# A change to a kernel

A Trainium2 kernel in raw Bass. Each change is traced through the code before it is run; then its result is given, and at the end why.

## The inputs

The reference program's inputs, by name, type and shape:

~~~text
x: float32 [16, 128, 128]
ctx_1024: float32 [16, 128, 128]
L0_attn_Wq: float32 [128, 128]
L0_attn_Wk: float32 [128, 128]
L0_attn_Wv: float32 [128, 128]
L0_xattn_Wq: float32 [128, 128]
L0_xattn_bq: float32 [128]
L0_xattn_Wk: float32 [128, 128]
L0_xattn_bk: float32 [128]
L0_xattn_Wv: float32 [128, 128]
L0_xattn_bv: float32 [128]
L0_xattn_Wo: float32 [128, 128]
L0_xattn_bo: float32 [128]
L0_ffn_router_w: float32 [8, 128]
L0_ffn_expert_weights: float32 [8, 128, 128]
~~~

## The kernel

This version passes the check below. Parts that the changes do not touch are left out, as marked.

~~~python
from contextlib import ExitStack
import numpy as np
import concourse.bass as bass
from concourse import mybir
from concourse.alu_op_type import AluOpType as ALU
ACT = mybir.ActivationFunctionType
AX = mybir.AxisListType
F32 = mybir.dt.float32
BF16 = mybir.dt.bfloat16
B, N, C = 16, 128, 128
H, D = 16, 8
E = 8
GB = 4
NG = B // GB
TW = GB * N
HALF = H // 2
TERMS = 6
SLOTS = 8
ROWS = TERMS * D
SHIFT_ROWS = slice(ROWS, ROWS + 4)
SELF, CROSS, FFN = "self", "cross", "ffn"
LINKS = 14
EPS = 1e-5
class Step:
    def __init__(self, i, c, per=4):
        self.i, self.c, self.per = i, c, per
    def __add__(self, k):
        return Step(self.i, self.c + k, self.per)
    def count(self, per=1, more=0):
        static = per * self.c + more
        return static if self.i is None else self.i * (per * self.per) + static
    def turn(self, per=1, more=0):
        static = per * (self.c // 4) + more
        return static if self.i is None else self.i * per + static
    def slot(self, n):
        return self.c % n
def build(nc, x, ctx_in, wq1, wk1, wv1, wq2, bq2, wk2, bk2, wv2, bv2, wo2, bo2, router, experts,
          ident, order, rotate, cosines, sines, out):
    with ExitStack() as stack:
        def sb(name, shape, dt=F32):
            return stack.enter_context(nc.sbuf_tensor(name, shape, dt))
        def sem(name):
            return stack.enter_context(nc.semaphore(name))
        ps01 = stack.enter_context(nc.psum_tensor("ps01", [128, 2, 512], F32))
        ps23 = stack.enter_context(nc.psum_tensor("ps23", [128, 2, 512], F32))
        ps4 = stack.enter_context(nc.psum_tensor("ps4", [128, 512], F32))
        ps5 = stack.enter_context(nc.psum_tensor("ps5", [128, 512], F32))
        ps6 = stack.enter_context(nc.psum_tensor("ps6", [128, 512], F32))
        ps7 = stack.enter_context(nc.psum_tensor("ps7", [128, 512], F32))
# ... lines 50 to 61 left out
        zero_rows = sb("zero_rows", [128, B * N], BF16)
        minus_ones = sb("minus_ones", [2, 4 * HALF * N], BF16)
        before = sb("before", [128, E, E])
        minus_half = sb("minus_half", [128, B])
# ... lines 66 to 69 left out
        mean, rstd = sb("mean", [128, B]), sb("rstd", [128, B])
        ln_a, ln_b, ln_c, ln_d, ln_e, ln_f = (sb(f"ln_{n}", [128, B]) for n in "abcdef")
# ... lines 72 to 74 left out
        rope_a = [sb(f"rope_a{o}", [128, TW]) for o in range(2)]
        rope_b = [sb(f"rope_b{o}", [128, TW]) for o in range(2)]
        full = [sb(f"full{o}", [128, TW]) for o in range(2)]
        rest = [sb(f"rest{o}", [128, TW]) for o in range(2)]
        part = [sb(f"part{o}", [128, 3, TW], BF16) for o in range(2)]
        vall = sb("vall", [128, B, C])
        qst = [sb(f"qst{q}", [128, HALF, N], BF16) for q in range(4)]
        kst = sb("kst", [128, 4, 2, HALF, N], BF16)
# ... lines 83 to 97 left out
        xe = [sb(f"xe{q}", [128, N]) for q in range(2)]
        acc = [[sb(f"acc{q}{h}", [128, C]) for h in range(2)] for q in range(2)]
        result = sb("result", [128, B, C])
        scratch = [nc.dram_tensor(f"scratch{o}", [NG, 2, SLOTS, 64, TW], BF16).ap() for o in range(2)]
        const_in, weights_in, x_in, ctx_in_done, experts_in = (
            sem(n) for n in ("const_in", "weights_in", "x_in", "ctx_in_done", "experts_in"))
        pool_const, dve_const, kst_zero, w_ps, w_sb, fill_out = (
# ... lines 105 to 107 left out
        rstd_done = {k: sem(f"rstd_done_{k}") for k in (SELF, CROSS, FFN)}
        PROJECT = ("xh_done",
# ... lines 110 to 112 left out
                   "q_read", "k_read",
                   "q_full", "k_full",
                   "part1", "rest", "part2", "part3",
                   "v_sb",
                   "q_out", "k_out")
        ATTEND = ("s_ps", "max_done",
                  "shift_hi", "shift_done", "shift_ps", "shift_sb",
                  "r_ps", "exp_done",
# ... lines 121 to 123 left out
                  "att_ps", "att_sb", "y_ps", "bias_done",
                  "hid_done", "stat_done")
        S = {(ph, n): sem(f"{ph}_{n}") for ph in (SELF, CROSS) for n in PROJECT + ATTEND}
        stack_in = {(ph, q): sem(f"{ph}_stack_in{q}") for ph in (SELF, CROSS) for q in range(4)}
        shift_in = {(ph, q): sem(f"{ph}_shift_in{q}") for ph in (SELF, CROSS) for q in range(4)}
        (f_xh, f_xps, f_xsb, f_logits, f_logits_read, f_exp, f_link, f_gate,
         f_xe, f_y, f_acc, f_result, f_out) = (
            sem(f"ffn_{n}") for n in ("xh", "x_ps", "x_sb", "logits", "logits_read", "exp", "link", "gate",
                                      "xe", "y", "acc", "result", "out"))
        def need(eng, s, value):
            if not (isinstance(value, int) and value <= 0):
                eng.wait_ge(s, value)
        def groups(eng, body):
            body(Step(None, 0, 1))
            with eng.Fori(1, NG) as i:
                body(Step(i, 0, 1))
        def steps(eng, body):
            for c in range(-2, GB):
                body(Step(None, c))
            with eng.Fori(1, NG - 1) as i:
                for c in range(GB):
                    body(Step(i, c))
            for c in range(B - GB, B + 4):
                body(Step(None, c))
        def tiles(eng, front, expert):
            front(Step(None, 0, 1))
            front(Step(None, 1, 1))
            for c in range(GB):
                expert(Step(None, c))
            with eng.Fori(1, NG - 1) as i:
                front(Step(i, 1, 1))
                for c in range(GB):
                    expert(Step(i, c))
            for c in range(B - GB, B):
                expert(Step(None, c))
        def live(b):
            return b.i is not None or 0 <= b.c < B
        def of_group(t, g):
            return t[:, bass.ds(g.count(GB), GB)]
        def batches(ap):
            return ap.rearrange("p (b n) -> p b n", b=GB)
        block = stack.enter_context(nc.Block())
        @block.sync
        def _(sp):
            for dst, src in ((ident_s, ident), (order_s, order), (rotate_s, rotate), (cos_s, cosines), (sin_s, sines)):
                sp.dma_start(dst[:, :], src).then_inc(const_in, 16)
            for n, w in enumerate((wq1, wk1, wv1, wq2, wk2, wv2, wo2)):
                sp.dma_start(raw[:, n, :], w).then_inc(weights_in, 16)
            for n, v in enumerate((bq2, bk2)):
                sp.dma_start(bqk_raw[:, n:n + 1], v.rearrange("(c a) -> c a", a=1)).then_inc(weights_in, 16)
            for n, v in enumerate((bv2, bo2)):
                sp.dma_start(brow[:, n, :], v.rearrange("(a c) -> a c", a=1)).then_inc(weights_in, 16)
            sp.dma_start(router_raw[:, :], router).then_inc(weights_in, 16)
            sp.dma_start(context[:, :, :], ctx_in.rearrange("b n c -> n b c")).then_inc(ctx_in_done, 16)
            sp.dma_start(experts_s[:, :, :], experts.rearrange("e h o -> h e o")).then_inc(experts_in, 16)
            sp.wait_ge(pool_const, 1)
            for a in range(2):
                sp.dma_start(scratch[0][:, a, TERMS:SLOTS].rearrange("g t c n -> (t c) g n"),
                             zero_rows[:, :].rearrange("c (g n) -> c g n", g=NG)).then_inc(fill_out, 16)
            sp.wait_ge(kst_zero, 1)
            for a in range(2):
                sp.dma_start(kst[ROWS + 2 * a:ROWS + 2 * a + 2, :, a, :, :].rearrange("r q p n -> r q (p n)"),
                             minus_ones[:, :].rearrange("r (q c) -> r q c", q=4)).then_inc(fill_out, 16)
            def store_parts(ph, g):
                for o, stored in enumerate(("q_out", "k_out")):
                    sp.wait_ge(S[ph, "part2"], g.count(2, o + 1))
                    sp.wait_ge(S[ph, "part3"], g.count(2, o + 1))
                    for n, (first, count) in enumerate(((0, 3), (3, 2), (5, 1))):
                        src = part[0][:, 0:count, :] if o == 0 else part[1][:, n:n + 1, :].broadcast_to([128, count, TW])
                        for a in range(2):
                            dst = scratch[o][g.count(1), a, first:first + count].rearrange("t c n -> c t n")
                            sp.dma_start(dst, src[64 * a:64 * a + 64, :, :]).then_inc(S[ph, stored], 16)
            def attend(ph):
                def load(b):
                    q = b.slot(4)
                    src = scratch[0][b.turn()].rearrange("a t (d p) (b n) -> (a t d) p b n", d=D, b=GB)
                    sp.dma_start(qst[q][:, :, :], src[:, :, q, :]).then_inc(stack_in[ph, q], 16)
                    for a in range(2):
                        src = scratch[1][b.turn(), a, 0:TERMS].rearrange("t (d p) (b n) -> (t d) p b n", d=D, b=GB)
                        sp.dma_start(kst[64 * a:64 * a + ROWS, q, a, :, :], src[:, :, q, :]).then_inc(stack_in[ph, q], 16)
                sp.wait_ge(S[ph, "q_out"], 16 * TERMS * NG)
                sp.wait_ge(S[ph, "k_out"], 16 * TERMS * NG)
                if ph == SELF:
                    sp.wait_ge(fill_out, 16 * 4)
                for c in range(4):
                    load(Step(None, c))
                def step(t):
                    b = t + 1
                    if live(b):
                        sp.wait_ge(S[ph, "shift_sb"], b.count(1, 1))
                        sp.dma_start(qst[b.slot(4)][SHIFT_ROWS, :, :], shift_t[b.slot(2)][:, :]).then_inc(
                            shift_in[ph, b.slot(4)], 16)
                    if live(t) and live(t + 4):
                        sp.wait_ge(S[ph, "r_ps"], t.count(2, 2))
                        load(t + 4)
                steps(sp, step)
            for ph in (SELF, CROSS):
                groups(sp, lambda g: store_parts(ph, g))
                attend(ph)
            for g in range(NG):
                own = slice(GB * g, GB * (g + 1))
                sp.wait_ge(f_result, GB * (g + 1))
                sp.dma_start(out[own].rearrange("b n c -> n b c"), result[:, own, :]).then_inc(f_out, 16)
            sp.wait_ge(f_out, 16 * NG)
        @block.tensor
        def _(pe):
# ... lines 230 to 239 left out
            pe.matmul(ps4[:, 128:384], ones_row[:, :], brow[:, :, :].rearrange("a b c -> a (b c)"),
                      start=True, stop=True).then_inc(w_ps, 1)
            pe.wait_ge(w_sb, 1)
            def project(ph, g):
                pe.wait_ge(S[ph, "xh_done"], g.count(1, 1))
                need(pe, S[ph, "x_sb"], g.count(1))
                for j in range(GB):
                    last = pe.transpose(ps5[:, N * j:N * j + N], xh[:, j, :], ident_s[:, :])
                    if ph == CROSS:
                        last = pe.transpose(ps6[:, N * j:N * j + N], cg[:, j, :], ident_s[:, :])
                last.then_inc(S[ph, "x_ps"], 1)
                w_q, w_k, w_v = (Q1, K1, V1) if ph == SELF else (Q2, K2, V2)
                src = xt if ph == SELF else ct
                pe.wait_ge(S[ph, "x_sb"], g.count(1, 1))
                need(pe, S[ph, "q_read"], g.count(1))
                last = pe.matmul(ps01[:, 0], wt[:, w_q, :], xt[:, :], start=True, stop=True)
                if ph == SELF:
                    last = pe.matmul(ps01[:, 1], wt[:, RQ1, :], xt[:, :], start=True, stop=True)
                last.then_inc(S[ph, "proj"], 1)
                need(pe, S[ph, "k_read"], g.count(1))
                last = pe.matmul(ps23[:, 0], wt[:, w_k, :], src[:, :], start=True, stop=True)
                if ph == SELF:
                    last = pe.matmul(ps23[:, 1], wt[:, RK1, :], src[:, :], start=True, stop=True)
                last.then_inc(S[ph, "proj"], 1)
                need(pe, S[ph, "v_sb"], g.count(1))
                for j in range(GB):
                    last = pe.matmul(ps4[:, C * j:C * j + C], src[:, N * j:N * j + N], wt[:, w_v, :], start=True, stop=True)
                last.then_inc(S[ph, "proj"], 1)
            def attend(ph):
                def scores(b, u):
                    q = b.slot(4)
                    if u == 0:
                        pe.wait_ge(stack_in[ph, q], b.turn(48, 48))
                    need(pe, S[ph, "max_done"], b.count(2, u))
                    for p in range(4 * u, 4 * u + 4):
                        for a in range(2):
                            last = pe.matmul(ps01[:, a, N * (p % 4):N * (p % 4) + N], qst[q][:, p, :], kst[:, q, a, p, :],
                                             start=True, stop=True)
                    last.then_inc(S[ph, "s_ps"], 1)
                def shifted(b, u):
                    q = b.slot(4)
                    if u == 0:
                        pe.wait_ge(shift_in[ph, q], b.turn(16, 16))
                    need(pe, S[ph, "exp_done"], b.count(2, u))
                    for p in range(4 * u, 4 * u + 4):
                        for a in range(2):
                            last = pe.matmul(ps23[:, a, N * (p % 4):N * (p % 4) + N], kst[:, q, a, p, :], qst[q][:, p, :],
                                             start=True, stop=True)
                    last.then_inc(S[ph, "r_ps"], 1)
# ... lines 289 to 301 left out
                def step(t):
# ... lines 303 to 333 left out
                    if ph == CROSS and live(b):
                        pe.wait_ge(S[ph, "att_sb"], b.count(1, 1))
                        pe.matmul(ps7[:, N:N + C], att_t[b.slot(2)][:, :], wt[:, O2, :], start=True,
                                  stop=True).then_inc(S[ph, "y_ps"], 1)
                    if live(t + -1):
                        weigh(t + -1, 1)
                steps(pe, step)
            for ph in (SELF, CROSS):
                groups(pe, lambda g: project(ph, g))
                attend(ph)
            def front(g):
                pe.wait_ge(f_xh, g.count(1, 1))
                need(pe, f_xsb, g.count(1))
                for j in range(GB):
                    last = pe.transpose(ps5[:, N * j:N * j + N], xh[:, j, :], ident_s[:, :])
                last.then_inc(f_xps, 1)
                pe.wait_ge(f_xsb, g.count(1, 1))
                need(pe, f_logits_read, g.count(1))
                for j in range(GB):
                    last = pe.matmul(ps6[:, E * j:E * j + E], xt[:, N * j:N * j + N], router_t[:, :], start=True, stop=True)
                last.then_inc(f_logits, 1)
            def expert(b):
                y = (ps01, ps23)[b.slot(2)]
                pe.wait_ge(f_xe, b.count(1, 1))
                need(pe, f_acc, b.count(8, -8))
                for h in range(2):
                    last = pe.matmul(y[:, h], xe[b.slot(2)][:, :],
                                     experts_s[:, 4 * h:4 * h + 4, :].rearrange("h e o -> h (e o)"), start=True, stop=True)
                last.then_inc(f_y, 1)
# ... lines 363 to 365 left out
        def _(act):
            act.dma_start(hid[:, :, :], x.rearrange("b n c -> n b c")).then_inc(x_in, 16)
            act.wait_ge(w_ps, 1)
            for n in range(2):
                nc.scalar.copy(wt[:, 4 * n:4 * n + 4, :].rearrange("i n o -> i (n o)"), ps01[:, n])
            nc.scalar.copy(wt[:, 8, :], ps23[:, 0, 0:128])
            nc.scalar.copy(bqk[:, :], ps4[:, 0:2])
            nc.scalar.copy(router_t[:, :], ps4[:, 8:8 + E])
            nc.scalar.copy(bvo[:, :, :].rearrange("n a c -> n (a c)"), ps4[:, 128:384]).then_inc(w_sb, 1)
            act.wait_ge(w_sb, 1)
            def project(ph, g):
                act.wait_ge(S[ph, "x_ps"], g.count(1, 1))
                need(act, S[ph, "proj"], g.count(3))
                last = nc.scalar.copy(xt[:, :], ps5[:, :])
                if ph == CROSS:
                    last = nc.scalar.copy(ct[:, :], ps6[:, :])
                last.then_inc(S[ph, "x_sb"], 1)
                for o, (read, whole, stored) in enumerate((("q_read", "q_full", "q_out"), ("k_read", "k_full", "k_out"))):
                    if ph == CROSS:
                        act.wait_ge(S[ph, "proj"], g.count(3, o + 1))
                        need(act, S[ph, "rest"], g.count(2, o - 1))
                        nc.scalar.activation(full[o][:, :], (ps01, ps23)[o][:, 0], ACT.Identity,
                                             bias=bqk[:, o:o + 1]).then_inc(S[ph, read], 1)
                        act.wait_ge(S[ph, read], g.count(1, 1))
                    else:
                        act.wait_ge(S[ph, whole], g.count(1, 1))
                    need(act, S[ph, stored], g.count(16 * TERMS))
                    nc.scalar.copy(part[o][:, 0, :], full[o][:, :]).then_inc(S[ph, "part1"], 1)
                if ph == SELF:
                    act.wait_ge(S[ph, "proj"], g.count(3, 3))
                    nc.scalar.copy(of_group(vall, g), batches(ps4[:, :])).then_inc(S[ph, "v_sb"], 1)
                for o in range(2):
                    act.wait_ge(S[ph, "rest"], g.count(2, o + 1))
                    nc.scalar.copy(part[o][:, 1, :], rest[o][:, :]).then_inc(S[ph, "part2"], 1)
            def attend(ph):
                def exponentials(b, u):
                    act.wait_ge(S[ph, "r_ps"], b.count(2, u + 1))
                    if u == 0:
                        need(act, S[ph, "pv"], b.count(1, -1))
                    nc.scalar.activation(probs[b.slot(2)][:, u, :, :, :].rearrange("m a p n -> m (a p n)"),
                                         ps23[:, :, :].rearrange("m a n -> m (a n)"), ACT.Exp,
                                         scale=D ** -0.5).then_inc(S[ph, "exp_done"], 1)
                def step(t):
                    if live(t):
                        exponentials(t, 0)
                    b = t + 1
                    if live(b):
                        act.wait_ge(S[ph, "shift_ps"], b.count(1, 1))
                        old = b + -2
                        if live(old):
                            act.wait_ge(shift_in[ph, old.slot(4)], old.turn(16, 16))
                        nc.scalar.copy(shift_t[b.slot(2)][:, :], ps5[0:4 * HALF, 0:N // 2].bitcast(BF16)).then_inc(
                            S[ph, "shift_sb"], 1)
                    b = t + -3
                    if ph == CROSS and live(b):
                        act.wait_ge(S[ph, "att_ps"], b.count(1, 1))
                        need(act, S[ph, "y_ps"], b.count(1, -1))
                        nc.scalar.copy(att_t[b.slot(2)][:, :], ps7[:, 0:N]).then_inc(S[ph, "att_sb"], 1)
                    if live(t):
                        exponentials(t, 1)
                    b = t + -1
                    if live(b):
                        act.wait_ge(S[ph, "pv"], b.count(1, 1))
                        need(act, S[ph, "ot_ps"], b.count(1, -1))
                        nc.scalar.copy(ot[b.slot(2)][:, :, :].rearrange("c r n -> c (r n)"), ps4[:, 0:2 * N]).then_inc(
                            S[ph, "ot_sb"], 1)
                steps(act, step)
            for ph in (SELF, CROSS):
                groups(act, lambda g: project(ph, g))
                attend(ph)
            def front(g):
                act.wait_ge(f_xps, g.count(1, 1))
                need(act, f_logits, g.count(1))
                nc.scalar.copy(xt[:, :], ps5[:, :])
                nc.scalar.copy(of_group(xt_all, g), batches(ps5[:, :])).then_inc(f_xsb, 1)
                act.wait_ge(f_logits_read, g.count(1, 1))
                nc.scalar.activation(g_p[:, :, :], g_l[:, :, :], ACT.Exp).then_inc(f_exp, 1)
            def expert(b):
                act.wait_ge(f_xsb, b.turn(1, 1))
                need(act, f_y, b.count(1, -1))
                nc.scalar.copy(xe[b.slot(2)][:, :], xt_all[:, b.count(), :]).then_inc(f_xe, 1)
            tiles(act, front, expert)
        @block.vector
        def _(dve):
# ... lines 450 to 456 left out
            def layernorm(done, k):
                ln = ln_step[k]
                dve.wait_ge(done, B)
                nc.vector.tensor_tensor(ln_a[:, :], stats[:, :, 1], stats[:, :, 4], ALU.add).then_inc(ln, 1)
                nc.vector.tensor_tensor(ln_b[:, :], stats[:, :, 1], stats[:, :, 4], ALU.subtract).then_inc(ln, 1)
                nc.vector.tensor_tensor(ln_c[:, :], stats[:, :, 2], stats[:, :, 5], ALU.add).then_inc(ln, 1)
                dve.wait_ge(ln, 3)
                nc.vector.tensor_scalar(mean[:, :], ln_a[:, :], 0.5, None, ALU.mult).then_inc(ln, 1)
                nc.vector.scalar_tensor_tensor(ln_d[:, :], ln_b[:, :], 0.25, ln_b[:, :], ALU.mult, ALU.mult).then_inc(ln, 1)
                dve.wait_ge(ln, 5)
                nc.vector.scalar_tensor_tensor(ln_e[:, :], ln_c[:, :], 1.0 / C, ln_d[:, :], ALU.mult, ALU.add).then_inc(ln, 1)
                dve.wait_ge(ln, 6)
                nc.vector.tensor_scalar(ln_f[:, :], ln_e[:, :], EPS, None, ALU.add).then_inc(ln, 1)
                dve.wait_ge(rstd_done[k], 1)
            def normalise(g, last_read, done):
                need(dve, last_read, g.count(1))
                for j in range(GB):
                    b = g.count(GB, j)
                    last = nc.vector.tensor_scalar(xh[:, j, :], hid[:, b, :], mean[:, bass.ds(b, 1)], rstd[:, bass.ds(b, 1)],
                                                   ALU.subtract, ALU.mult)
                if done is not None:
                    last.then_inc(done, 1)
            def project(ph, g):
                if ph == CROSS:
                    normalise(g, S[ph, "x_ps"], None)
                    nc.vector.tensor_copy(cg[:, :, :], of_group(context, g)).then_inc(S[ph, "xh_done"], 1)
                    dve.wait_ge(S[ph, "proj"], g.count(3, 3))
                    nc.vector.tensor_tensor(of_group(vall, g), batches(ps4[:, :]), bvo[:, 0:1, :].broadcast_to([128, GB, C]),
                                            ALU.add).then_inc(S[ph, "v_sb"], 1)
                    return
                normalise(g, S[ph, "x_ps"], S[ph, "xh_done"])
                cos_g = cos_s[:, :].unsqueeze(1).broadcast_to([128, GB, N])
                sin_g = sin_s[:, :].unsqueeze(1).broadcast_to([128, GB, N])
                for o, (ps, read, whole) in enumerate(((ps01, "q_read", "q_full"), (ps23, "k_read", "k_full"))):
                    dve.wait_ge(S[ph, "proj"], g.count(3, o + 1))
                    need(dve, S[ph, whole], g.count(1))
                    nc.vector.tensor_tensor(batches(rope_a[o][:, :]), batches(ps[:, 0]), cos_g, ALU.mult)
                    nc.vector.tensor_tensor(batches(rope_b[o][:, :]), batches(ps[:, 1]), sin_g, ALU.mult).then_inc(S[ph, read], 1)
                    if o == 0:
                        dve.wait_ge(S[ph, read], g.count(1, 1))
                        need(dve, S[ph, "rest"], g.count(2, -1))
                        nc.vector.tensor_tensor(full[0][:, :], rope_a[0][:, :], rope_b[0][:, :], ALU.add).then_inc(S[ph, whole], 1)
            def attend(ph):
                def maxima(b, u):
                    dve.wait_ge(S[ph, "s_ps"], b.count(2, u + 1))
                    if u == 0:
                        need(dve, S[ph, "shift_done"], b.count(1, -1))
                    nc.vector.tensor_reduce(smax[b.slot(2)][:, :, 4 * u:4 * u + 4],
                                            ps01[:, :, :].rearrange("n a (p m) -> n a p m", p=4), AX.X,
                                            ALU.max).then_inc(S[ph, "max_done"], 1)
                def step(t):
                    if live(t + 2):
                        maxima(t + 2, 0)
                    b = t + -2
                    if live(b):
                        q = b.slot(2)
                        heads = ps6[:, 0:2 * N].rearrange("n (h e) -> n h e", h=H)
                        dve.wait_ge(S[ph, "ot_ps"], b.count(1, 1))
                        nc.vector.reciprocal(rsum[q][:, :].unsqueeze(2), heads[:, :, D:D + 1]).then_inc(S[ph, "rsum_done"], 1)
                        dve.wait_ge(S[ph, "rsum_done"], b.count(1, 1))
                        need(dve, S[ph, "hid_done" if ph == SELF else "att_ps"], b.count(1, -1))
                        nc.vector.tensor_tensor(att[q][:, :, :], heads[:, :, 0:D],
                                                rsum[q][:, :].unsqueeze(2).broadcast_to([128, H, D]),
                                                ALU.mult).then_inc(S[ph, "att_done"], 1)
                    if live(t + 2):
                        maxima(t + 2, 1)
                    b = t + -3
                    if ph == CROSS and live(b):
                        dve.wait_ge(S[ph, "y_ps"], b.count(1, 1))
                        dve.wait_ge(S[ph, "bias_done"], b.count(1, 1))
                        nc.vector.tensor_tensor(hid[:, b.count(), :], ps7[:, N:N + C], hid[:, b.count(), :],
                                                ALU.add).then_inc(S[ph, "hid_done"], 1)
                    b = t + (-3 if ph == SELF else -4)
                    if live(b):
                        dve.wait_ge(S[ph, "hid_done"], b.count(1, 1))
                        nc.vector.bn_stats(stats[:, b.count(), :], hid[:, b.count(), :]).then_inc(S[ph, "stat_done"], 1)
                steps(dve, step)
            layernorm(x_stats, SELF)
            groups(dve, lambda g: project(SELF, g))
            attend(SELF)
            layernorm(S[SELF, "stat_done"], CROSS)
            dve.wait_ge(ctx_in_done, 16)
            groups(dve, lambda g: project(CROSS, g))
            attend(CROSS)
            layernorm(S[CROSS, "stat_done"], FFN)
            dve.wait_ge(pool_const, 3)
            def front(g):
                links = []
                def link(ins):
                    links.append(ins)
                    ins.then_inc(f_link, 1)
                    dve.wait_ge(f_link, g.count(LINKS, len(links)))
                logits = ps6[:, 0:GB * E].rearrange("n (b e) -> n b e", b=GB)
                per_tile = lambda k: g_s[:, k, :].unsqueeze(2).broadcast_to([128, GB, E])
                other = g_q[:, :, :].unsqueeze(2).broadcast_to([128, GB, E, E])
                mine = g_q[:, :, :].unsqueeze(3).broadcast_to([128, GB, E, E])
                normalise(g, f_xps, f_xh)
                dve.wait_ge(f_logits, g.count(1, 1))
                link(nc.vector.tensor_reduce(g_s[:, 0, :], logits, AX.X, ALU.max))
                nc.vector.tensor_tensor(g_l[:, :, :], logits, per_tile(0), ALU.subtract).then_inc(f_logits_read, 1)
                dve.wait_ge(f_exp, g.count(1, 1))
                link(nc.vector.tensor_reduce(g_s[:, 1, :], g_p[:, :, :], AX.X, ALU.add))
                link(nc.vector.reciprocal(g_s[:, 2, :], g_s[:, 1, :]))
                link(nc.vector.tensor_tensor(g_q[:, :, :], g_p[:, :, :], per_tile(2), ALU.mult))
                nc.vector.tensor_tensor(g_gt[:, :, :, :], other, mine, ALU.is_gt)
                link(nc.vector.tensor_tensor(g_eq[:, :, :, :], other, mine, ALU.is_equal))
                link(nc.vector.tensor_tensor(g_lo[:, :, :, :], g_eq[:, :, :, :],
                                             before[:, :, :].unsqueeze(1).broadcast_to([128, GB, E, E]), ALU.mult))
                link(nc.vector.tensor_tensor(g_eq[:, :, :, :], g_gt[:, :, :, :], g_lo[:, :, :, :], ALU.add))
                link(nc.vector.tensor_reduce(g_r[:, :, :], g_eq[:, :, :, :], AX.X, ALU.add))
                link(nc.vector.scalar_tensor_tensor(g_w[:, :, :], g_r[:, :, :], 1.5, g_q[:, :, :], ALU.is_lt, ALU.mult))
                link(nc.vector.tensor_reduce(g_s[:, 3, :], g_w[:, :, :], AX.X, ALU.add))
                link(nc.vector.tensor_scalar(g_s[:, 4, :], g_s[:, 3, :], 1e-6, None, ALU.add))
                link(nc.vector.reciprocal(g_s[:, 5, :], g_s[:, 4, :]))
                link(nc.vector.tensor_tensor(of_group(gate, g), g_w[:, :, :], per_tile(5), ALU.mult))
                link(nc.vector.tensor_tensor(g_r[:, :, :], of_group(gate, g), g_q[:, :, :], ALU.mult))
                nc.vector.tensor_reduce(of_group(gbias, g), g_r[:, :, :], AX.X, ALU.add).then_inc(f_gate, 1)
                assert len(links) == LINKS
# ... lines 575 to 594 left out
        def _(pool):
            nc.gpsimd.memset(zeros[:, :], 0.0)
            nc.gpsimd.memset(minus_ones[:, :], -1.0)
            nc.gpsimd.memset(zero_rows[:, :], 0.0).then_inc(pool_const, 1)
            nc.gpsimd.memset(minus_half[:, :], -0.5)
            for q in range(2):
                nc.gpsimd.memset(vpad[q][:, :, :, :], 0.0)
            nc.gpsimd.memset(before[:, :, :], 0.0).then_inc(pool_const, 1)
            pool.wait_ge(pool_const, 2)
            for q in range(2):
                for s in range(2):
# ... lines 606 to 608 left out
            last.then_inc(pool_const, 1)
            pool.wait_ge(pool_const, 3)
            def root(k):
                pool.wait_ge(ln_step[k], 7)
                nc.gpsimd.tensor_tensor(rstd[:, :], ln_f[:, :], minus_half[:, :], ALU.pow).then_inc(rstd_done[k], 1)
            def project(ph, g):
                def less_first(o):
                    pool.wait_ge(S[ph, "part1"], g.count(2, o + 1))
                    need(pool, S[ph, "part2"], g.count(2, o - 1))
                    nc.gpsimd.tensor_tensor(rest[o][:, :], full[o][:, :], part[o][:, 0, :], ALU.subtract).then_inc(S[ph, "rest"], 1)
                less_first(0)
                if ph == SELF:
                    pool.wait_ge(S[ph, "k_read"], g.count(1, 1))
                    nc.gpsimd.tensor_tensor(full[1][:, :], rope_a[1][:, :], rope_b[1][:, :], ALU.add).then_inc(S[ph, "k_full"], 1)
                less_first(1)
                for o in range(2):
                    pool.wait_ge(S[ph, "part2"], g.count(2, o + 1))
                    pool.wait_ge(S[ph, "rest"], g.count(2, o + 1))
                    nc.gpsimd.tensor_tensor(part[o][:, 2, :], rest[o][:, :], part[o][:, 1, :], ALU.subtract).then_inc(S[ph, "part3"], 1)
            def attend(ph):
                pool.wait_ge(S[ph, "v_sb"], NG)
                pool.wait_ge(S[ph, "xh_done"], NG)
                def step(t):
                    b = t
                    if live(b):
                        need(pool, S[ph, "pv"], b.count(1, -1))
                        values = vall[:, b.count(), :].rearrange("m (j s d) -> m j s d", s=2, d=D)
                        for s in range(2):
                            last = nc.gpsimd.tensor_tensor(vpad[b.slot(2)][:, :, s, 2 * D * s:2 * D * s + D], values[:, :, s, :],
                                                           zeros[:, :].rearrange("n (j d) -> n j d", j=HALF), ALU.add)
                        last.then_inc(S[ph, "vpad_done"], 1)
                    b = t + -2
                    if live(b):
                        row = hid[:, b.count(), :]
                        if ph == SELF:
                            pool.wait_ge(S[ph, "att_done"], b.count(1, 1))
                            nc.gpsimd.tensor_tensor(row, att[b.slot(2)][:, :, :].rearrange("n h d -> n (h d)"), row,
                                                    ALU.add).then_inc(S[ph, "hid_done"], 1)
                        else:
                            nc.gpsimd.tensor_tensor(row, bvo[:, 1, :], row, ALU.add).then_inc(S[ph, "bias_done"], 1)
                    b = t + 2
                    if live(b):
                        q = b.slot(2)
                        pool.wait_ge(S[ph, "max_done"], b.count(2, 2))
                        need(pool, S[ph, "shift_ps"], b.count(1, -1))
                        nc.gpsimd.tensor_tensor(shift[q][:, :, 0, :], smax[q][:, :, :],
                                                zeros[:, 0:H].rearrange("n (a p) -> n a p", a=2), ALU.add).then_inc(S[ph, "shift_hi"], 1)
                        pool.wait_ge(S[ph, "shift_hi"], b.count(1, 1))
                        nc.gpsimd.tensor_tensor(shift[q][:, :, 1, :], smax[q][:, :, :], shift[q][:, :, 0, :],
                                                ALU.subtract).then_inc(S[ph, "shift_done"], 1)
                steps(pool, step)
            for ph in (SELF, CROSS):
                root(ph)
                groups(pool, lambda g: project(ph, g))
                attend(ph)
            root(FFN)
            def expert(b):
                pool.wait_ge(f_acc, b.count(8, 8))
                nc.gpsimd.tensor_tensor(result[:, b.count(), :], acc[b.slot(2)][0][:, :], acc[b.slot(2)][1][:, :],
                                        ALU.add).then_inc(f_result, 1)
            tiles(pool, lambda g: None, expert)
NAMES = ["x", "ctx_1024", "L0_attn_Wq", "L0_attn_Wk", "L0_attn_Wv", "L0_xattn_Wq", "L0_xattn_bq", "L0_xattn_Wk",
# ... lines 671 to 690 left out
def kernel(**inputs):
# ... lines 692 to 695 left out
    for name, a in [(n, np.ascontiguousarray(inputs[n])) for n in NAMES] + list(shape_constants().items()):
        arrays[f"in_{name}"] = a
        args.append(nc.dram_tensor(f"in_{name}", a.shape, mybir.dt.from_np(a.dtype), kind="ExternalInput").ap())
    args.append(nc.dram_tensor("out", (B, N, C), F32, kind="ExternalOutput").ap())
# ... lines 700 to 703 left out
~~~

## The check

Each version is built for the chip and then run in the instruction-level simulator with its race detector on. The run must end, and the outputs must be finite and agree with the reference within bounds. A version can fail by a data race, a semaphore race, a deadlock, NaN or inf, wrong values, a read of memory that it has not written, or a refusal by the build. The simulator fills memory that was never written with NaN and refuses most reads of bytes that still belong to an earlier tile. The race detector takes semaphore waits and drains, with what follows from them, as order. Queue order serves between TensorE's matmuls and transposes, except in the row-tile case below; on another engine it does not order a compute instruction's write after an earlier compute instruction's read, whatever the distance. It also counts as data races, when nothing orders them, two engines on one PSUM bank and 32-partition quadrant, reads included; two matmuls from different row tiles of one tiling mode into one bank and quadrant; and two Pool instructions in which different Q7 cores both read or both write the same 16 partitions, the cores being counted from each operand's start partition. A wait on an engine's compute instruction covers its earlier compute instructions. Most reads of SBUF or PSUM bytes last written under another tensor's name are refused, padding included.

## Change 1, to the kernel above

~~~diff
--- before.py
+++ after.py
@@ -18,6 +18,7 @@
 SLOTS = 8
 ROWS = TERMS * D
 SHIFT_ROWS = slice(ROWS, ROWS + 4)
+STORED = B * N // 2
 SELF, CROSS, FFN = "self", "cross", "ffn"
 LINKS = 14
 EPS = 1e-5
@@ -76,7 +77,7 @@
         rope_b = [sb(f"rope_b{o}", [128, TW]) for o in range(2)]
         full = [sb(f"full{o}", [128, TW]) for o in range(2)]
         rest = [sb(f"rest{o}", [128, TW]) for o in range(2)]
-        part = [sb(f"part{o}", [128, 3, TW], BF16) for o in range(2)]
+        part = [sb(f"part{o}", [128, 3, B * N], BF16) for o in range(2)]
         vall = sb("vall", [128, B, C])
         qst = [sb(f"qst{q}", [128, HALF, N], BF16) for q in range(4)]
         kst = sb("kst", [128, 4, 2, HALF, N], BF16)
@@ -98,7 +99,7 @@
         xe = [sb(f"xe{q}", [128, N]) for q in range(2)]
         acc = [[sb(f"acc{q}{h}", [128, C]) for h in range(2)] for q in range(2)]
         result = sb("result", [128, B, C])
-        scratch = [nc.dram_tensor(f"scratch{o}", [NG, 2, SLOTS, 64, TW], BF16).ap() for o in range(2)]
+        scratch = [nc.dram_tensor(f"scratch{o}", [2, SLOTS, 64, B * N], BF16).ap() for o in range(2)]
         const_in, weights_in, x_in, ctx_in_done, experts_in = (
             sem(n) for n in ("const_in", "weights_in", "x_in", "ctx_in_done", "experts_in"))
         pool_const, dve_const, kst_zero, w_ps, w_sb, fill_out = (
@@ -113,8 +114,7 @@
                    "q_read", "k_read",
                    "q_full", "k_full",
                    "part1", "rest", "part2", "part3",
-                   "v_sb",
-                   "q_out", "k_out")
+                   "v_sb")
         ATTEND = ("s_ps", "max_done",
                   "shift_hi", "shift_done", "shift_ps", "shift_sb",
                   "r_ps", "exp_done",
@@ -124,6 +124,7 @@
                   "att_ps", "att_sb", "y_ps", "bias_done",
                   "hid_done", "stat_done")
         S = {(ph, n): sem(f"{ph}_{n}") for ph in (SELF, CROSS) for n in PROJECT + ATTEND}
+        parts_out = {(ph, r): sem(f"{ph}_parts_out{r}") for ph in (SELF, CROSS) for r in range(2)}
         stack_in = {(ph, q): sem(f"{ph}_stack_in{q}") for ph in (SELF, CROSS) for q in range(4)}
         shift_in = {(ph, q): sem(f"{ph}_shift_in{q}") for ph in (SELF, CROSS) for q in range(4)}
         (f_xh, f_xps, f_xsb, f_logits, f_logits_read, f_exp, f_link, f_gate,
@@ -134,9 +135,10 @@
             if not (isinstance(value, int) and value <= 0):
                 eng.wait_ge(s, value)
         def groups(eng, body):
-            body(Step(None, 0, 1))
-            with eng.Fori(1, NG) as i:
-                body(Step(i, 0, 1))
+            body(Step(None, 0, 1), True)
+            with eng.Fori(1, NG - 1) as i:
+                body(Step(i, 0, 1), True)
+            body(Step(None, NG - 1, 1), False)
         def steps(eng, body):
             for c in range(-2, GB):
                 body(Step(None, c))
@@ -162,6 +164,8 @@
             return t[:, bass.ds(g.count(GB), GB)]
         def batches(ap):
             return ap.rearrange("p (b n) -> p b n", b=GB)
+        def part_of(o, n, g):
+            return part[o][:, n, bass.ds(g.count(TW), TW)]
         block = stack.enter_context(nc.Block())
         @block.sync
         def _(sp):
@@ -178,35 +182,38 @@
             sp.dma_start(experts_s[:, :, :], experts.rearrange("e h o -> h e o")).then_inc(experts_in, 16)
             sp.wait_ge(pool_const, 1)
             for a in range(2):
-                sp.dma_start(scratch[0][:, a, TERMS:SLOTS].rearrange("g t c n -> (t c) g n"),
-                             zero_rows[:, :].rearrange("c (g n) -> c g n", g=NG)).then_inc(fill_out, 16)
+                sp.dma_start(scratch[0][a, TERMS:SLOTS].rearrange("t c n -> (t c) n"), zero_rows[:, :]).then_inc(fill_out, 16)
             sp.wait_ge(kst_zero, 1)
             for a in range(2):
                 sp.dma_start(kst[ROWS + 2 * a:ROWS + 2 * a + 2, :, a, :, :].rearrange("r q p n -> r q (p n)"),
                              minus_ones[:, :].rearrange("r (q c) -> r q c", q=4)).then_inc(fill_out, 16)
-            def store_parts(ph, g):
-                for o, stored in enumerate(("q_out", "k_out")):
-                    sp.wait_ge(S[ph, "part2"], g.count(2, o + 1))
-                    sp.wait_ge(S[ph, "part3"], g.count(2, o + 1))
+            def store_parts(ph, r):
+                tokens = slice(r * STORED, (r + 1) * STORED)
+                for o in range(2):
+                    sp.wait_ge(S[ph, "part2"], NG * r + NG - 1 + o)
+                    sp.wait_ge(S[ph, "part3"], NG * r + NG - 1 + o)
                     for n, (first, count) in enumerate(((0, 3), (3, 2), (5, 1))):
-                        src = part[0][:, 0:count, :] if o == 0 else part[1][:, n:n + 1, :].broadcast_to([128, count, TW])
+                        src = part[0][:, 0:count, tokens] if o == 0 else part[1][:, n:n + 1, tokens].broadcast_to(
+                            [128, count, STORED])
                         for a in range(2):
-                            dst = scratch[o][g.count(1), a, first:first + count].rearrange("t c n -> c t n")
-                            sp.dma_start(dst, src[64 * a:64 * a + 64, :, :]).then_inc(S[ph, stored], 16)
+                            sp.dma_start(scratch[o][a, first:first + count, :, tokens].rearrange("t c n -> c t n"),
+                                         src[64 * a:64 * a + 64]).then_inc(parts_out[ph, r], 16)
             def attend(ph):
                 def load(b):
                     q = b.slot(4)
-                    src = scratch[0][b.turn()].rearrange("a t (d p) (b n) -> (a t d) p b n", d=D, b=GB)
-                    sp.dma_start(qst[q][:, :, :], src[:, :, q, :]).then_inc(stack_in[ph, q], 16)
+                    token = bass.ds(b.count(N), N)
+                    sp.dma_start(qst[q][:, :, :], scratch[0].rearrange("a t (d p) n -> (a t d) p n", d=D)[:, :, token]).then_inc(
+                        stack_in[ph, q], 16)
                     for a in range(2):
-                        src = scratch[1][b.turn(), a, 0:TERMS].rearrange("t (d p) (b n) -> (t d) p b n", d=D, b=GB)
-                        sp.dma_start(kst[64 * a:64 * a + ROWS, q, a, :, :], src[:, :, q, :]).then_inc(stack_in[ph, q], 16)
-                sp.wait_ge(S[ph, "q_out"], 16 * TERMS * NG)
-                sp.wait_ge(S[ph, "k_out"], 16 * TERMS * NG)
+                        src = scratch[1][a, 0:TERMS].rearrange("t (d p) n -> (t d) p n", d=D)
+                        sp.dma_start(kst[64 * a:64 * a + ROWS, q, a, :, :], src[:, :, token]).then_inc(stack_in[ph, q], 16)
+                sp.wait_ge(parts_out[ph, 0], 16 * 4 * 3)
                 if ph == SELF:
                     sp.wait_ge(fill_out, 16 * 4)
                 for c in range(4):
                     load(Step(None, c))
+                store_parts(ph, 1)
+                sp.wait_ge(parts_out[ph, 1], 16 * 4 * 3)
                 def step(t):
                     b = t + 1
                     if live(b):
@@ -218,7 +225,7 @@
                         load(t + 4)
                 steps(sp, step)
             for ph in (SELF, CROSS):
-                groups(sp, lambda g: store_parts(ph, g))
+                store_parts(ph, 0)
                 attend(ph)
             for g in range(NG):
                 own = slice(GB * g, GB * (g + 1))
@@ -240,7 +247,7 @@
             pe.matmul(ps4[:, 128:384], ones_row[:, :], brow[:, :, :].rearrange("a b c -> a (b c)"),
                       start=True, stop=True).then_inc(w_ps, 1)
             pe.wait_ge(w_sb, 1)
-            def project(ph, g):
+            def turn(ph, g):
                 pe.wait_ge(S[ph, "xh_done"], g.count(1, 1))
                 need(pe, S[ph, "x_sb"], g.count(1))
                 for j in range(GB):
@@ -248,6 +255,7 @@
                     if ph == CROSS:
                         last = pe.transpose(ps6[:, N * j:N * j + N], cg[:, j, :], ident_s[:, :])
                 last.then_inc(S[ph, "x_ps"], 1)
+            def project(ph, g, more):
                 w_q, w_k, w_v = (Q1, K1, V1) if ph == SELF else (Q2, K2, V2)
                 src = xt if ph == SELF else ct
                 pe.wait_ge(S[ph, "x_sb"], g.count(1, 1))
@@ -265,6 +273,8 @@
                 for j in range(GB):
                     last = pe.matmul(ps4[:, C * j:C * j + C], src[:, N * j:N * j + N], wt[:, w_v, :], start=True, stop=True)
                 last.then_inc(S[ph, "proj"], 1)
+                if more:
+                    turn(ph, g + 1)
             def attend(ph):
                 def scores(b, u):
                     q = b.slot(4)
@@ -339,7 +349,8 @@
                         weigh(t + -1, 1)
                 steps(pe, step)
             for ph in (SELF, CROSS):
-                groups(pe, lambda g: project(ph, g))
+                turn(ph, Step(None, 0, 1))
+                groups(pe, lambda g, more: project(ph, g, more))
                 attend(ph)
             def front(g):
                 pe.wait_ge(f_xh, g.count(1, 1))
@@ -373,14 +384,15 @@
             nc.scalar.copy(router_t[:, :], ps4[:, 8:8 + E])
             nc.scalar.copy(bvo[:, :, :].rearrange("n a c -> n (a c)"), ps4[:, 128:384]).then_inc(w_sb, 1)
             act.wait_ge(w_sb, 1)
-            def project(ph, g):
+            def copy_inputs(ph, g):
                 act.wait_ge(S[ph, "x_ps"], g.count(1, 1))
                 need(act, S[ph, "proj"], g.count(3))
                 last = nc.scalar.copy(xt[:, :], ps5[:, :])
                 if ph == CROSS:
                     last = nc.scalar.copy(ct[:, :], ps6[:, :])
                 last.then_inc(S[ph, "x_sb"], 1)
-                for o, (read, whole, stored) in enumerate((("q_read", "q_full", "q_out"), ("k_read", "k_full", "k_out"))):
+            def project(ph, g, more):
+                for o, (read, whole) in enumerate((("q_read", "q_full"), ("k_read", "k_full"))):
                     if ph == CROSS:
                         act.wait_ge(S[ph, "proj"], g.count(3, o + 1))
                         need(act, S[ph, "rest"], g.count(2, o - 1))
@@ -389,14 +401,17 @@
                         act.wait_ge(S[ph, read], g.count(1, 1))
                     else:
                         act.wait_ge(S[ph, whole], g.count(1, 1))
-                    need(act, S[ph, stored], g.count(16 * TERMS))
-                    nc.scalar.copy(part[o][:, 0, :], full[o][:, :]).then_inc(S[ph, "part1"], 1)
-                if ph == SELF:
-                    act.wait_ge(S[ph, "proj"], g.count(3, 3))
-                    nc.scalar.copy(of_group(vall, g), batches(ps4[:, :])).then_inc(S[ph, "v_sb"], 1)
+                    nc.scalar.copy(part_of(o, 0, g), full[o][:, :]).then_inc(S[ph, "part1"], 1)
+                    if ph == SELF and o == 0:
+                        act.wait_ge(S[ph, "proj"], g.count(3, 3))
+                        nc.scalar.copy(of_group(vall, g), batches(ps4[:, :])).then_inc(S[ph, "v_sb"], 1)
+                        if more:
+                            copy_inputs(ph, g + 1)
+                if ph == CROSS and more:
+                    copy_inputs(ph, g + 1)
                 for o in range(2):
                     act.wait_ge(S[ph, "rest"], g.count(2, o + 1))
-                    nc.scalar.copy(part[o][:, 1, :], rest[o][:, :]).then_inc(S[ph, "part2"], 1)
+                    nc.scalar.copy(part_of(o, 1, g), rest[o][:, :]).then_inc(S[ph, "part2"], 1)
             def attend(ph):
                 def exponentials(b, u):
                     act.wait_ge(S[ph, "r_ps"], b.count(2, u + 1))
@@ -431,7 +446,8 @@
                             S[ph, "ot_sb"], 1)
                 steps(act, step)
             for ph in (SELF, CROSS):
-                groups(act, lambda g: project(ph, g))
+                copy_inputs(ph, Step(None, 0, 1))
+                groups(act, lambda g, more: project(ph, g, more))
                 attend(ph)
             def front(g):
                 act.wait_ge(f_xps, g.count(1, 1))
@@ -467,8 +483,8 @@
                 nc.vector.scalar_tensor_tensor(ln_e[:, :], ln_c[:, :], 1.0 / C, ln_d[:, :], ALU.mult, ALU.add).then_inc(ln, 1)
                 dve.wait_ge(ln, 6)
                 nc.vector.tensor_scalar(ln_f[:, :], ln_e[:, :], EPS, None, ALU.add).then_inc(ln, 1)
-                dve.wait_ge(rstd_done[k], 1)
-            def normalise(g, last_read, done):
+            def normalise(g, k, last_read, done):
+                dve.wait_ge(rstd_done[k], g.count(1, 1))
                 need(dve, last_read, g.count(1))
                 for j in range(GB):
                     b = g.count(GB, j)
@@ -476,15 +492,18 @@
                                                    ALU.subtract, ALU.mult)
                 if done is not None:
                     last.then_inc(done, 1)
-            def project(ph, g):
+            def inputs(ph, g):
+                normalise(g, ph, S[ph, "x_ps"], S[ph, "xh_done"] if ph == SELF else None)
                 if ph == CROSS:
-                    normalise(g, S[ph, "x_ps"], None)
                     nc.vector.tensor_copy(cg[:, :, :], of_group(context, g)).then_inc(S[ph, "xh_done"], 1)
+            def project(ph, g, more):
+                if more:
+                    inputs(ph, g + 1)
+                if ph == CROSS:
                     dve.wait_ge(S[ph, "proj"], g.count(3, 3))
                     nc.vector.tensor_tensor(of_group(vall, g), batches(ps4[:, :]), bvo[:, 0:1, :].broadcast_to([128, GB, C]),
                                             ALU.add).then_inc(S[ph, "v_sb"], 1)
                     return
-                normalise(g, S[ph, "x_ps"], S[ph, "xh_done"])
                 cos_g = cos_s[:, :].unsqueeze(1).broadcast_to([128, GB, N])
                 sin_g = sin_s[:, :].unsqueeze(1).broadcast_to([128, GB, N])
                 for o, (ps, read, whole) in enumerate(((ps01, "q_read", "q_full"), (ps23, "k_read", "k_full"))):
@@ -492,10 +511,9 @@
                     need(dve, S[ph, whole], g.count(1))
                     nc.vector.tensor_tensor(batches(rope_a[o][:, :]), batches(ps[:, 0]), cos_g, ALU.mult)
                     nc.vector.tensor_tensor(batches(rope_b[o][:, :]), batches(ps[:, 1]), sin_g, ALU.mult).then_inc(S[ph, read], 1)
-                    if o == 0:
-                        dve.wait_ge(S[ph, read], g.count(1, 1))
-                        need(dve, S[ph, "rest"], g.count(2, -1))
-                        nc.vector.tensor_tensor(full[0][:, :], rope_a[0][:, :], rope_b[0][:, :], ALU.add).then_inc(S[ph, whole], 1)
+                    dve.wait_ge(S[ph, read], g.count(1, 1))
+                    need(dve, S[ph, "rest"], g.count(2, o - 1))
+                    nc.vector.tensor_tensor(full[o][:, :], rope_a[o][:, :], rope_b[o][:, :], ALU.add).then_inc(S[ph, whole], 1)
             def attend(ph):
                 def maxima(b, u):
                     dve.wait_ge(S[ph, "s_ps"], b.count(2, u + 1))
@@ -532,11 +550,13 @@
                         nc.vector.bn_stats(stats[:, b.count(), :], hid[:, b.count(), :]).then_inc(S[ph, "stat_done"], 1)
                 steps(dve, step)
             layernorm(x_stats, SELF)
-            groups(dve, lambda g: project(SELF, g))
+            inputs(SELF, Step(None, 0, 1))
+            groups(dve, lambda g, more: project(SELF, g, more))
             attend(SELF)
             layernorm(S[SELF, "stat_done"], CROSS)
             dve.wait_ge(ctx_in_done, 16)
-            groups(dve, lambda g: project(CROSS, g))
+            inputs(CROSS, Step(None, 0, 1))
+            groups(dve, lambda g, more: project(CROSS, g, more))
             attend(CROSS)
             layernorm(S[CROSS, "stat_done"], FFN)
             dve.wait_ge(pool_const, 3)
@@ -550,7 +570,7 @@
                 per_tile = lambda k: g_s[:, k, :].unsqueeze(2).broadcast_to([128, GB, E])
                 other = g_q[:, :, :].unsqueeze(2).broadcast_to([128, GB, E, E])
                 mine = g_q[:, :, :].unsqueeze(3).broadcast_to([128, GB, E, E])
-                normalise(g, f_xps, f_xh)
+                normalise(g, FFN, f_xps, f_xh)
                 dve.wait_ge(f_logits, g.count(1, 1))
                 link(nc.vector.tensor_reduce(g_s[:, 0, :], logits, AX.X, ALU.max))
                 nc.vector.tensor_tensor(g_l[:, :, :], logits, per_tile(0), ALU.subtract).then_inc(f_logits_read, 1)
@@ -610,21 +630,19 @@
             pool.wait_ge(pool_const, 3)
             def root(k):
                 pool.wait_ge(ln_step[k], 7)
-                nc.gpsimd.tensor_tensor(rstd[:, :], ln_f[:, :], minus_half[:, :], ALU.pow).then_inc(rstd_done[k], 1)
+                for g in range(NG):
+                    own = slice(GB * g, GB * (g + 1))
+                    nc.gpsimd.tensor_tensor(rstd[:, own], ln_f[:, own], minus_half[:, own], ALU.pow).then_inc(rstd_done[k], 1)
             def project(ph, g):
-                def less_first(o):
+                for o in range(2):
                     pool.wait_ge(S[ph, "part1"], g.count(2, o + 1))
                     need(pool, S[ph, "part2"], g.count(2, o - 1))
-                    nc.gpsimd.tensor_tensor(rest[o][:, :], full[o][:, :], part[o][:, 0, :], ALU.subtract).then_inc(S[ph, "rest"], 1)
-                less_first(0)
-                if ph == SELF:
-                    pool.wait_ge(S[ph, "k_read"], g.count(1, 1))
-                    nc.gpsimd.tensor_tensor(full[1][:, :], rope_a[1][:, :], rope_b[1][:, :], ALU.add).then_inc(S[ph, "k_full"], 1)
-                less_first(1)
+                    need(pool, S[ph, "part3"], g.count(2, o - 1))
+                    nc.gpsimd.tensor_tensor(rest[o][:, :], full[o][:, :], part_of(o, 0, g), ALU.subtract).then_inc(S[ph, "rest"], 1)
                 for o in range(2):
                     pool.wait_ge(S[ph, "part2"], g.count(2, o + 1))
                     pool.wait_ge(S[ph, "rest"], g.count(2, o + 1))
-                    nc.gpsimd.tensor_tensor(part[o][:, 2, :], rest[o][:, :], part[o][:, 1, :], ALU.subtract).then_inc(S[ph, "part3"], 1)
+                    nc.gpsimd.tensor_tensor(part_of(o, 2, g), rest[o][:, :], part_of(o, 1, g), ALU.subtract).then_inc(S[ph, "part3"], 1)
             def attend(ph):
                 pool.wait_ge(S[ph, "v_sb"], NG)
                 pool.wait_ge(S[ph, "xh_done"], NG)
@@ -659,7 +677,7 @@
                 steps(pool, step)
             for ph in (SELF, CROSS):
                 root(ph)
-                groups(pool, lambda g: project(ph, g))
+                groups(pool, lambda g, more: project(ph, g))
                 attend(ph)
             root(FFN)
             def expert(b):
~~~

### Trace

1. The hunks, in diff order.
   - Constant `STORED` = 16*128//2 = 1024 tokens.
   - `part[o]` grows from [128,3,512] to [128,3,2048] BF16.
   - `scratch` becomes [2,8,64,2048].
   - `q_out` and `k_out` go; `parts_out[ph, r]` comes.
   - `groups` peels the last group and passes `more`; `part_of` indexes by group.
   - SP: a flat zero fill; `store_parts(ph, r)` by halves; loads of b 0..3 move ahead of the second half's stores.
   - PE: the transposes split off as `turn`, run one group ahead.
   - ACT: `copy_inputs` split off and moved; the `stored` wait is removed.
   - DVE: `normalise` waits `rstd_done[k]` per group; `inputs` runs one group ahead; `full[1]` moves here.
   - Pool: `root` in four slices, `project` without the `full[1]` add and with a `part3` wait.

2. Space. `part` grows from 2*3072 to 2*12288 bytes, 18432 more per partition. The printed tensors sum to about 98 KB. Lines 50 to 61 and others are left out, so the total cannot be formed. The shapes implied by the uses (hid, context, xt_all at 8192 each, probs, weights) suggest roughly 180 KB against about 208 KiB usable, as the Trainium skill's SBUF page gives it. No refusal is visible.

3. `groups`. g = 0, then i = 1, 2, then `Step(None, 3, 1)`. `count(1)` gives 0, 1, 2, 3, and `of_group` starts at 0, 4, 8, 12. `g + 1` with i = 2 gives `2*1 + 1` = 3. The last body has `more` False, so no group 4 is touched.

4. Store counts. Does `NG * r + NG - 1 + o` cover the half? For r=0 it is 3 and 4. Group 1 brings `part2` to 2*1+1 = 3 for o=0 and 4 for o=1. For r=1 it is 7 and 8, which is group 3. Tokens 0..1023 are groups 0 and 1. Transfers per half: 2 operands * 3 pieces * 2 halves = 12, so 192 = `16 * 4 * 3`. Exact.

5. Load layout. `"a t (d p) n -> (a t d) p n"` has strides a = 8*64*2048, t = 64*2048, d = 8*2048, which merge into 128 rows. `token` starts at 128*b, and for i=2, c=3, t+4 it is 15*128 = 1920, in bounds. The fill writes `scratch[0][a, 6:8]` as 128 rows of 2048 from `zero_rows` [128,2048]. First loads read tokens 0..511, written by half 0. Later loads follow `sp.wait_ge(parts_out[ph, 1], 16 * 4 * 3)`.

6. Does the removed `need(act, S[ph, stored], ...)` leave `part` unprotected? Within a phase each group has its own columns. CROSS rewrites them only after `stat_done` reached 16, which needs loads issued after both `parts_out` waits. Closed by that chain; `scratch` reuse closes through the PE's `stack_in` waits.

7. DVE and Pool in SELF, g=1. `normalise(2)` waits `rstd_done` 3 and `x_ps` 2, so `xh` has been read. `full[1]` waits `rest` >= 2, the o=1 subtraction of group 0, itself after `part1`. `rope_a[1]` is rewritten after `k_full` >= 1. Pool's `rest[o]` waits `part2` and `part3` >= 2+o-1, the last readers of group 0. `mean` written by DVE is covered since Pool's `root` waited `ln_step` 7. The four `root` slices use the same partitions and disjoint columns, and `rstd_done` reaches 4; FFN fronts wait 1, 2, 3, 4.

8. Is there a cycle? PE `project(g)` finishes its three `proj` increments, then `turn` waits `xh_done` g+2, which DVE gives at the start of its `project(g)`. ACT's `copy_inputs(g+1)` waits `x_ps` g+2 and `proj` 3(g+1), both supplied without ACT's later `part1`. `cg` is rewritten after `x_ps` g+1. `ps5` and `ps6` are rewritten after `x_sb` g+1. No cycle.

9. What else did the old SP waits give? Previously loads waited `q_out` and `k_out` for all NG groups. Those stores followed `part3` of group 3, so every `stack_in` implied that group 3's `q_read` and `k_read` had happened. The new line is `sp.wait_ge(parts_out[ph, 0], 16 * 4 * 3)`, then `load(Step(None, c))`: it implies groups 0 and 1 only.

10. Who relied on that? PE `scores(0, 0)` waits `stack_in[ph, 0]` >= 48, and `need(pe, S[ph, "max_done"], b.count(2, u))` has value 0, so no wait. It writes `ps01[:, a, ...]` for a = 0, 1. The last projection wrote `ps01` for group 3 after `need(pe, S[ph, "q_read"], g.count(1))` = 3, which covers group 2's read. The k and v matmuls of group 3 wait `k_read` 3 and `v_sb` 3. No printed PE line waits for `q_read` 4.

11. Does anything else order it? In SELF, DVE reads `ps[:, 0]` and `ps[:, 1]` of group 3 into the rope tensors and increments `q_read` to 4. DVE's reads for group 3 wait `proj` 10, so they may run late. PE's last incidental wait is `x_sb` 4, given by ACT after `proj` 9, before group 3's q matmul. `stack_in` 48 comes from loads issued before `store_parts(ph, 1)`, so the later `part3` waits do not precede it. The write of `ps01` and the DVE read are unordered, in the same banks and quadrants. The Trainium skill's PSUM page states that such an overlap of two engines is a collision. CROSS has the same gap with ACT's Identity read of `ps01[:, 0]`.

12. Could omitted PE lines hold the wait? Lines 289 to 301 and 303 to 333 are left out; the diff changes none of them, and nothing printed supplies one. Other banks: `shifted(0, 0)` on `ps23` waits `shift_in`, which descends from `max_done` on DVE after all of DVE's projection reads, so it closes in SELF. In CROSS the `ps23` reads are ACT's; `shift_sb` from ACT, issued after its projections, closes it.

13. Weighing. Counts, layouts and cycles close. In SELF the one open access is `scores(0, 0)` into `ps01` while group 3's projection may still be read. The detector judges order from waits, so it needs no lucky timing. The forecast is a data race on PSUM in the SELF phase, with a left-out PE wait as the only visible escape.

Verdict before the run: it fails with a data race (chance of passing: 12 in 100).

### Result

The version failed with a data race.

~~~text
PsumBankConflict: PSUM bank conflict (core 0): PE WRITE(ps01) and the earlier DVE READ(ps01) both use PSUM bank 0, partitions 0-31, and nothing orders them: the earlier instruction is DVE instruction #61 and engine PE is only synchronized with DVE instructions through #59.
Prior Instruction I-3199 : DVE TensorTensor wait:S[self_q_full]>=3 out=[dt.float32@rope_a0_set:[[512, 128], [1, 512]]] in=[dt.float32@ps01_set:[[1024, 128], [1, 512]], dt.float32@cos_s_set:[[128, 128], [0, 4], [1, 128]]] op=AluOpType.mult 
Current Instruction I-493 :  PE Matmult wait:S[self_stack_in0]>=48 out=[dt.float32@ps01_set:[[1024, 128], [1, 128]]] in=[dt.bfloat16@kst_set:[[8192, 128], [1, 128]], dt.bfloat16@qst0_set:[[1024, 128], [1, 128]]] start_tensor_calc=True stop_tensor_calc=True tile_size=(128, 128) tile_position=(0, 0) 
~~~

## Trying a fix

Step 11 found this fault: I-493 is `scores(0, 0)` behind `self_stack_in0` >= 48, and I-3199, DVE #61, is group 3's `rope_a[0]` read of `ps01`, while PE is synchronized only through #59. PE needs `q_read` at `NG` before attending, in both phases.

~~~diff
--- before.py
+++ after.py
@@ -352,4 +352,5 @@
                 turn(ph, Step(None, 0, 1))
                 groups(pe, lambda g, more: project(ph, g, more))
+                pe.wait_ge(S[ph, "q_read"], NG)
                 attend(ph)
             def front(g):
~~~

`q_read` rises once a group, so 4 covers DVE's two reads of `ps01` in SELF and ACT's read in CROSS. Neither engine needs attention's scores to reach it, so no cycle arises. `ps23` is covered through `max_done` in SELF and `shift_sb` in CROSS, `ps4` likely through `v_sb` and `vpad_done`. No space or semaphore is added. The remaining risk is a second fault in left-out lines or in the reordered projection. Chance of passing: 87 in 100.

The patched version passed the check.

The run confirms that the `ps01` race was the only fault the check found; the patched version was not run on a chip. The patch cures the fault in both phases with one line. It gives up only the unsafe overlap of the first scores with group 3's q reads, and the early loads stay. The CROSS half was not tested alone. The forecast's "`ps4` likely" rests on left-out lines; no other place to mend shows.

## Why change 1 failed

The deciding rule, that two engines on one PSUM bank and quadrant need an order, is in the check's text. Before the change, the loads' wait on `q_out` and `k_out` for all groups supplied it, through `part3`, `rest` and `part1`.

The Trainium skill's page "PSUM — Partial Sum Buffer" says an actual overlap raises `PSUM_COLLISION` and spoils data, and nothing in the failing code prevents one, so a chip would be exposed too; how often the two meet is not run.

The trace in hindsight. The forecast was right. Steps 9 and 10 decided it, and step 11 named the pair the message reports.

One statement in step 11 is false: "PE's last incidental wait is `x_sb` 4". After it, group 3's projection still waits `q_read` 3, `k_read` 3 and `v_sb` 3, as step 10 lists; none covers group 3's reads.

Step 2's "roughly 180 KB" was a guess; the version built and ran, so its tensors fit, though the figure itself stays unchecked. The doubt of steps 12 and 13 over left-out PE lines is settled for SELF: no hidden wait helped. The CROSS gap of step 11 was not run on its own; the patched version waits for `q_read` there as well, so it lacks that gap.

To carry over. When DMA loads are moved ahead of part of the stores they used to follow, list the accesses that the old store wait ordered. Check that each later conflicting access, which in PSUM includes another engine's access to the same bank and quadrant, is still ordered after them, directly or through a chain of waits.
